# A change to a kernel

A Trainium2 kernel in raw Bass. Each change is traced through the code before it is run; then its result is given, and at the end why.

## The inputs

From the reference program:

~~~python
kernel_name = 'mk_gnn_resnorm_d4_gnn_r16_5ad15f'
~~~

The reference program's inputs, by name, type and shape:

~~~text
x: float32 [3125, 128]
src: int32 [103125]
dst: int32 [103125]
edge_weight: float32 [103125]
L0_gnn_Wq: float32 [128, 128]
L0_gnn_bq: float32 [128]
L0_gnn_Wk: float32 [128, 128]
L0_gnn_bk: float32 [128]
L0_gnn_Wv: float32 [128, 128]
L0_gnn_bv: float32 [128]
L0_gnn_Wo: float32 [128, 128]
L0_gnn_bo: float32 [128]
L0_gnn_ln1_g: float32 [128]
L0_gnn_ln1_b: float32 [128]
L0_gnn_W1: float32 [128, 512]
L0_gnn_b1: float32 [512]
L0_gnn_W2: float32 [512, 128]
L0_gnn_b2: float32 [128]
L0_gnn_ln2_g: float32 [128]
L0_gnn_ln2_b: float32 [128]
L1_gnn_W_self: float32 [2, 128, 128]
L1_gnn_b_self: float32 [2, 128]
L1_gnn_W_neigh: float32 [2, 128, 128]
L1_gnn_b_neigh: float32 [2, 128]
L1_gnn_layer_bias: float32 [2, 128]
L1_gnn_W_agg: float32 [128, 128]
L1_gnn_b_agg: float32 [128]
L2_gnn_W1l: float32 [128, 128]
L2_gnn_b1l: float32 [128]
L2_gnn_W1r: float32 [128, 128]
L2_gnn_b1r: float32 [128]
L2_gnn_a1: float32 [4, 32]
L2_gnn_c1: float32 [128]
L2_gnn_g1: float32 [128]
L2_gnn_be1: float32 [128]
L2_gnn_W2l: float32 [128, 128]
L2_gnn_b2l: float32 [128]
L2_gnn_W2r: float32 [128, 128]
L2_gnn_b2r: float32 [128]
L2_gnn_a2: float32 [4, 32]
L2_gnn_c2: float32 [128]
L2_gnn_g2: float32 [128]
L2_gnn_be2: float32 [128]
L2_gnn_W3l: float32 [128, 128]
L2_gnn_b3l: float32 [128]
L2_gnn_W3r: float32 [128, 128]
L2_gnn_b3r: float32 [128]
L2_gnn_a3: float32 [1, 128]
L2_gnn_c3: float32 [128]
L2_gnn_g3: float32 [128]
L2_gnn_be3: float32 [128]
L3_gnn_W: float32 [128, 128]
L3_gnn_b: float32 [128]
L3_gnn_gamma: float32 [128]
L3_gnn_beta: float32 [128]
~~~

## The kernel

This version passes the check below. Parts that the changes do not touch are left out, as marked.

~~~python
from contextlib import ExitStack
import concourse.bass as bass
import concourse.mybir as mybir
F32 = mybir.dt.float32
I32 = mybir.dt.int32
ALU = mybir.AluOpType
ACT = mybir.ActivationFunctionType
X_AXIS = mybir.AxisListType.X
P = 128
N_NODES = 3125
N_EDGES = 103125
D = 128
BLOCKS = -(-N_NODES // P)
GROUP = 4
WIDE = GROUP * D
GROUPS = -(-BLOCKS // GROUP)
BLOCKS_PAD = GROUPS * GROUP
NODES_PAD = BLOCKS_PAD * P
FULL_BLOCKS = N_NODES // P
LAST_NODES = N_NODES - FULL_BLOCKS * P
CHUNKS = -(-N_EDGES // P)
BODY = 16
TURNS = -(-(CHUNKS + BLOCKS - 1) // BODY)
STEPS = TURNS * BODY
STEP_GROUPS = STEPS // GROUP
BODY_GROUPS = BODY // GROUP
HALF = BODY // 2
STEP_COLS = -(-STEPS // P)
STEPS_PAD = STEP_COLS * P
EDGES_PER_ROW = CHUNKS + 2
TABLE_CHUNKS = EDGES_PER_ROW
FULL_ROWS = N_EDGES // EDGES_PER_ROW
LAST_EDGES = N_EDGES - FULL_ROWS * EDGES_PER_ROW
NO_NODE = 2 * 4096
EXTRA = 9
COLUMNS = 8 * 512
PARTS = 3
PART_COLS = PARTS * EXTRA
PART_WIDE = 128
EXTRA_SPLIT = 10
EXTRA_AT = BLOCKS * D
EXTRA_REST_AT = 7 * 512
assert EXTRA_AT + (EXTRA_SPLIT - 1) * PART_COLS + PART_WIDE <= EXTRA_REST_AT
assert EXTRA_REST_AT + (BLOCKS - EXTRA_SPLIT - 1) * PART_COLS + PART_WIDE <= COLUMNS
BIG = 1e30
SLOPE = 0.2
LN_EPS = 1e-5
class Count:
    def __init__(self, sem):
        self.sem, self.base = sem, 0
    def at(self, n):
        return n + self.base
    def advance(self, n):
        self.base += n
class Builder:
    def __init__(self, nc, ctx, ins, out):
        self.nc, self.ctx, self.ins, self.out = nc, ctx, ins, out
        self.counts = {}
        self.names = 0
    def sb(self, ctx, name, shape, dt=F32):
        self.names += 1
        return ctx.enter_context(self.nc.sbuf_tensor(f"{name}_{self.names}", shape, dt))
    def dram(self, name, shape, dt=F32):
        return self.nc.dram_tensor(f"scratch_{name}", shape, dt).ap()
    def fresh(self):
        self.names += 1
        return self.names
    def count(self, name):
        if name not in self.counts:
            self.counts[name] = Count(self.ctx.enter_context(self.nc.semaphore(f"s_{name}")))
        return self.counts[name]
    def bank(self, b):
        return self.ps[:, b * 512:(b + 1) * 512]
class Chain:
    def __init__(self, eng, count):
        self.eng, self.count, self.n = eng, count, 0
    def __call__(self, ins):
        self.n += 1
        ins.then_inc(self.count.sem, 1)
        self.eng.wait_ge(self.count.sem, self.count.at(self.n))
def rows_of(vec, n):
    return bass.AP(tensor=vec.tensor, offset=vec.offset, ap=[[0, P], [1, n]])
def node_rows(table, lo, width):
    return table.rearrange("(b p) w -> p b w", p=P)[:, :, lo:lo + width]
def over_groups(t):
    return t.rearrange("p (k d) -> p k d", d=D)
def node_sweeps(B, steps):
    place, made = {}, {"tensor": 0, "vector": 0, "scalar": 0, "sync": 0}
    for name, eng, after, emit in steps:
# ... lines 90 to 97 left out
                def one(g):
                    for a in after:
                        producer, sweep = place[a]
                        eng.wait_ge(sems[producer].sem, sems[producer].at(sweep * GROUPS + 1) + g)
                    emit(eng, g).then_inc(sems[which].sem, 16 if which == "sync" else 1)
# ... lines 103 to 114 left out
def grp(t, g, width=WIDE):
    return t[:, bass.ds(g * width, width)]
def store_step(name, table, lo, src, after):
    return (name, "sync", after, lambda eng, g: eng.dma_start(
        node_rows(table, lo, D)[:, g * GROUP:(g + 1) * GROUP, :], over_groups(grp(src, g))))
def transpose_steps(B, name, src, dst, after):
    def turn(eng, g):
        for k in range(GROUP):
            c = g * WIDE + k * D
            ins = eng.transpose(B.ps[:, c:c + D], src[:, c:c + D], B.ident[:, :])
        return ins
    def keep(eng, g):
        return eng.activation(grp(dst, g), grp(B.ps, g), ACT.Copy)
    return [(name + ".turn", "tensor", after, turn), (name, "scalar", [name + ".turn"], keep)]
def matmul_step(name, B, parts, after):
    def mm(eng, g):
        for k in range(GROUP):
            c = g * WIDE + k * D
            for j, (xt, w) in enumerate(parts):
                ins = eng.matmul(B.ps[:, c:c + D], xt[:, c:c + D], w,
                                 start=(j == 0), stop=(j == len(parts) - 1))
        return ins
    return (name, "tensor", after, mm)
def add_row_step(name, dst, src, row, op, after):
    def f(eng, g):
        r = row[:, :].rearrange("p (o d) -> p o d", o=1).to_broadcast([P, GROUP, D])
        return eng.tensor_tensor(over_groups(grp(dst, g)), over_groups(grp(src, g)), r, op)
    return (name, "vector", after, f)
def add_step(name, dst, a, b, after, op=ALU.add):
    return (name, "vector", after, lambda eng, g: eng.tensor_tensor(grp(dst, g), grp(a, g), grp(b, g), op))
def scale_heads_step(name, dst, src, factor, heads, after):
    n = GROUP * heads
    def f(eng, g):
        s = grp(factor, g, n).rearrange("p (m o) -> p m o", o=1).to_broadcast([P, n, D // heads])
        return eng.tensor_tensor(grp(dst, g).rearrange("p (m d) -> p m d", m=n),
                                 grp(src, g).rearrange("p (m d) -> p m d", m=n), s, ALU.mult)
    return (name, "vector", after, f)
def leaky_step(name, dst, src, after):
    return (name, "vector", after, lambda eng, g: eng.scalar_tensor_tensor(
        out=grp(dst, g), in0=grp(src, g), scalar=SLOPE, in1=grp(src, g), op0=ALU.mult, op1=ALU.max))
def layernorm_steps(B, name, dst, src, after, gamma=None, beta=None):
    st, mv, rs = B.ln_stats, B.ln_mean_var, B.ln_rstd
    def stats(eng, g):
        for k in range(GROUP):
            ins = eng.bn_stats(st[:, bass.ds((g * GROUP + k) * 6, 6)], src[:, bass.ds(g * WIDE + k * D, D)])
        return ins
    def aggregate(eng, g):
        for k in range(GROUP):
            ins = eng.bn_aggr(mv[:, bass.ds((g * GROUP + k) * 2, 2)], st[:, bass.ds((g * GROUP + k) * 6, 6)])
        return ins
    def root(eng, g):
        var = grp(mv, g, GROUP * 2).rearrange("p (k c) -> p k c", c=2)[:, :, 1]
        return eng.activation(grp(rs, g, GROUP), var, ACT.Sqrt, bias=B.eps[:, 0:1])
    def inverse(eng, g):
        return eng.reciprocal(grp(rs, g, GROUP), grp(rs, g, GROUP))
    def block_of(g, k):
        return (bass.ds(g * WIDE + k * D, D), mv[:, bass.ds((g * GROUP + k) * 2, 1)],
                rs[:, bass.ds(g * GROUP + k, 1)])
    def normalise(eng, g):
        for k in range(GROUP):
            c, mean, rstd = block_of(g, k)
            ins = eng.tensor_scalar(dst[:, c], src[:, c], mean, rstd, ALU.subtract, ALU.mult)
        return ins
    def centre(eng, g):
        for k in range(GROUP):
            c, mean, _ = block_of(g, k)
            ins = eng.scalar_tensor_tensor(out=dst[:, c], in0=src[:, c], scalar=mean, in1=gamma[:, :],
                                           op0=ALU.subtract, op1=ALU.mult)
        return ins
    def scale(eng, g):
        for k in range(GROUP):
            c, _, rstd = block_of(g, k)
            ins = eng.scalar_tensor_tensor(out=dst[:, c], in0=dst[:, c], scalar=rstd, in1=beta[:, :],
                                           op0=ALU.mult, op1=ALU.add)
        return ins
# ... lines 190 to 199 left out
def load(B, pairs):
    landed = B.count("load")
    with B.nc.Block() as block:
        @block.sync
        def _(eng):
            for dst, src in pairs:
                eng.dma_start(dst, src, allow_slow_non_contiguous=True).then_inc(landed.sem, 16)
            eng.wait_ge(landed.sem, landed.at(16 * len(pairs)))
    landed.advance(16 * len(pairs))
def store(B, pairs):
    load(B, pairs)
def turn_weights(B, pairs):
    pe, act = B.count("turn_pe"), B.count("turn_act")
    with B.nc.Block() as block:
        @block.tensor
        def _(eng):
            for j, (_, src) in enumerate(pairs):
                eng.transpose(B.ps[:, j * 512:j * 512 + D], src, B.ident[:, :]).then_inc(pe.sem, 1)
        @block.scalar
        def _(eng):
            for j, (dst, _) in enumerate(pairs):
                eng.wait_ge(pe.sem, pe.at(j + 1))
                eng.activation(dst, B.ps[:, j * 512:j * 512 + D], ACT.Copy).then_inc(act.sem, 1)
    pe.advance(len(pairs))
    act.advance(len(pairs))
def backwards(row):
    return row[:, ::-1]
def sort_edges_if_needed(B, tab, dst_f, step_f, ones):
# ... lines 228 to 232 left out
    ve, pe, dma = B.count("edge_ve"), B.count("edge_pe"), B.count("edge_dma")
    token, wait_holder = B.count("sort_token").sem, B.count("sort_wait_holder").sem
    moved_in = [B.count(f"sort_moved{j}").sem for j in range(5)]
    with ExitStack() as ctx:
# ... lines 237 to 240 left out
        before, after = B.sb(ctx, "before", [P, P]), B.sb(ctx, "after", [P, P])
# ... lines 242 to 244 left out
        edge_p, key, count, rank, total, later, place = (
            B.sb(ctx, n, [P, 1]) for n in ("edge_p", "key", "count", "rank", "total", "later", "place"))
# ... lines 247 to 250 left out
        with nc.Block() as block:
            @block.sync
            def _(eng):
                eng.wait_ge(ve.sem, ve.at(1))
                flat = tab["dst"].tensor
                eng.dma_start(follow[0:P - 1, :], bass.AP(tensor=flat, offset=1, ap=[[EDGES_PER_ROW, P - 1], [1, EDGES_PER_ROW]])
                              ).then_inc(dma.sem, 16)
                eng.dma_start(follow[P - 1:P, 0:EDGES_PER_ROW - 1],
                              bass.AP(tensor=flat, offset=1 + (P - 1) * EDGES_PER_ROW,
                                      ap=[[EDGES_PER_ROW, 1], [1, EDGES_PER_ROW - 1]])).then_inc(dma.sem, 16)
            @block.vector
            def _(eng):
                link = Chain(eng, ve)
                link(eng.memset(follow[:, :], NO_NODE))
                eng.memset(zero[:, :], 0.0)
                eng.wait_ge(dma.sem, dma.at(32))
                link(eng.tensor_tensor(falls[:, :], follow[:, :], dst_f[:, :], ALU.is_lt))
                link(eng.tensor_reduce(n_falls[:, :], falls[:, :], X_AXIS, ALU.add))
                eng.tensor_copy(edge_p[:, :], step_f[:, 0:1])
                eng.tensor_scalar(before[:, :], B.iota[:, :], step_f[:, 0:1], None, ALU.is_lt)
                eng.tensor_scalar(after[:, :], B.iota[:, :], step_f[:, 0:1], None, ALU.is_gt)
                eng.wait_ge(pe.sem, pe.at(1))
                link(eng.tensor_scalar(flag[:, :], B.ps[:, 0:1], 1.0, None, ALU.min))
            @block.tensor
            def _(eng):
                eng.wait_ge(ve.sem, ve.at(3))
                eng.matmul(B.ps[:, 0:1], ones[:, :], n_falls[:, :], start=True, stop=True).then_inc(pe.sem, 1)
        ve.advance(4)
        pe.advance(1)
        dma.advance(32)
        def tt(dst, a, b, op):
            return ("vector", 1, lambda e, c: e.tensor_tensor(dst[:, :], a[:, :], b[:, :], op))
        def ts(dst, a, s1, s2, op1, op2=None):
            return ("vector", 1, lambda e, c: e.tensor_scalar(dst[:, :], a[:, :], s1, s2, op1, *([op2] if op2 else [])))
        def total_of(dst, src):
            return ("vector", 1, lambda e, c: e.tensor_reduce(dst[:, :], src[:, :], X_AXIS, ALU.add))
        def dma_step(make):
            return ("sync", 16, lambda e, c: e.dma_start(*make(c), allow_slow_non_contiguous=True))
        def scatter(table, index, src):
            return ("gpsimd", 1, lambda e, c: e.indirect_dma_start(
                table[:, :], bass.IndirectOffsetOnAxis(ap=index[:, 0:1], axis=0), src[:, :], None))
        def chunk_of(k, c):
            return tab[k][bass.ds(c, 1), :]
# ... lines 294 to 366 left out
def lay_out_edges(B):
# ... lines 368 to 372 left out
    L = STEPS * P
    B.keys = B.dram("keys", [L + 2, 1])
    keys = B.keys.tensor
    flat = {"src": ins["src"], "dst": ins["dst"], "w": ins["edge_weight"]}
    with ExitStack() as ctx:
# ... lines 378 to 396 left out
        key = B.sb(ctx, "key", [P, STEP_COLS, P])
# ... lines 398 to 402 left out
        ve, po, pe, dma = (B.count(n) for n in ("edge_ve", "edge_po", "edge_pe", "edge_dma"))
# ... lines 404 to 406 left out
        with nc.Block() as block:
            @block.vector
            def _(eng):
                eng.memset(full["src"][:, :], 0)
                eng.memset(full["dst"][:, :], NO_NODE)
                eng.memset(full["w"][:, :], 0.0)
                eng.memset(ones[:, :], 1.0)
                eng.memset(B.x[:, :], 0.0)
                eng.memset(B.eps[:, :], LN_EPS)
                eng.memset(B.zeros[:, :], 0.0)
                eng.memset(halo[:, 0:1], BIG)
                eng.memset(halo[:, 1:2], -2.0 * NO_NODE * BIG)
                eng.memset(B.ident[:, :], 0.0).then_inc(ve.sem, 1)
            @block.gpsimd
            def _(eng):
                eng.iota(iota_i[:, :], [[1, P]], base=0, channel_multiplier=0)
                eng.iota(step_i[:, :], [[P, STEP_COLS]], base=0, channel_multiplier=1)
                eng.iota(block_i[:, :], [[1, BLOCKS - 1]], base=1, channel_multiplier=0)
                eng.wait_ge(ve.sem, ve.at(1))
                eng.affine_select(out=B.ident[:, :], in_=B.ident[:, :], compare_op=ALU.not_equal, fill=1.0,
                                  base=0, pattern=[[-1, P]], channel_multiplier=1)
# ... lines 428 to 459 left out
        with nc.Block() as block:
            @block.vector
            def _(eng):
# ... lines 463 to 468 left out
                with eng.Fori(0, BLOCKS - 1) as b:
                    eng.wait_ge(ve.sem, ve.at(3) + b)
                    eng.tensor_scalar(junk[:, :], dst_f[:, :], first_step[:, bass.ds(b, 1)], 0.0, ALU.is_lt,
                                      ALU.add, accum_out=below[:, bass.ds(b, 1)]).then_inc(ve.sem, 1)
                eng.wait_ge(pe.sem, pe.at(1))
                link.n += BLOCKS - 1
# ... lines 475 to 486 left out
                link(eng.tensor_copy(chunk_i[:, :], chunk_f[:, :]))
                link(eng.tensor_scalar(base_f[:, :], block_f[:, :], float(P), None, ALU.mult))
            @block.tensor
            def _(eng):
                eng.wait_ge(ve.sem, ve.at(3 + BLOCKS - 1))
                eng.matmul(B.ps[:, 0:BLOCKS - 1], ones[:, :], below[:, :], start=True, stop=True).then_inc(pe.sem, 1)
        ve.advance(3 + BLOCKS - 1 + 10)
        pe.advance(1)
        sort_edges_if_needed(B, tab, dst_f, step_f, ones)
        with nc.Block() as block:
            @block.gpsimd
            def _(eng):
                n = 0
                for k in tab:
                    for c in range(STEP_COLS):
                        eng.indirect_dma_start(rows[k][:, c, :], None, tab[k][:, :],
                                               bass.IndirectOffsetOnAxis(ap=chunk_i[:, c:c + 1], axis=0)
                                               ).then_inc(gat.sem, 16)
                        n += 1
                eng.dma_start(block_of_step.rearrange("(c p) -> p c", p=P), block_f[:, :],
                              allow_slow_non_contiguous=True).then_inc(gat.sem, 16)
                n += 1
                eng.wait_ge(gat.sem, gat.at(16 * n))
        gat.advance(16 * (3 * STEP_COLS + 1))
        with nc.Block() as block:
            @block.sync
            def _(eng):
                eng.dma_start(reg_f[:, :], block_of_step.rearrange("(o s) -> o s", o=1)).then_inc(dma.sem, 16)
                eng.wait_ge(ve.sem, ve.at(4))
                for c in range(STEP_COLS):
                    m = min(P, STEPS - c * P)
                    eng.dma_start(bass.AP(tensor=keys, offset=1 + c * P * P, ap=[[P, m], [1, P]]),
                                  key[0:m, c, :]).then_inc(dma.sem, 16)
                eng.wait_ge(dma.sem, dma.at(16 * (1 + STEP_COLS)))
                for c in range(STEP_COLS):
                    m = min(P, STEPS - c * P)
                    eng.dma_start(key_next[0:m, c, :],
                                  bass.AP(tensor=keys, offset=2 + c * P * P, ap=[[P, m], [1, P]])).then_inc(dma.sem, 16)
            @block.vector
            def _(eng):
                link = Chain(eng, ve)
                eng.tensor_copy(src_f[:, :, :], rows["src"][:, :, :])
                eng.memset(key_next[:, :, :], 0.0)
                base = base_f[:, :].rearrange("p (c o) -> p c o", o=1).to_broadcast([P, STEP_COLS, P])
                link(eng.tensor_tensor(local[:, :, :], rows["dst"][:, :, :], base, ALU.subtract))
                link(eng.tensor_scalar(local[:, :, :], local[:, :, :], -0.5, P - 0.5, ALU.max, ALU.min))
                link(eng.tensor_tensor(key[:, :, :], local[:, :, :], base, ALU.add))
                link(eng.tensor_scalar(key[:, :, :], key[:, :, :], -BIG, None, ALU.mult))
                eng.wait_ge(dma.sem, dma.at(16 * (1 + 2 * STEP_COLS)))
                link(eng.tensor_tensor(key_next[:, :, :], key[:, :, :], key_next[:, :, :], ALU.not_equal))
                columns = B.columns[:, :].rearrange("p (i c s) -> p i c s", c=2, s=BODY)
                of_block = reg_f[:, 0:STEPS].rearrange("p (i s) -> p i s", s=BODY)
                beyond = far[:, 0:STEPS].rearrange("p (i s) -> p i s", s=BODY)
                link(eng.tensor_scalar(columns[:, :, 0, :], of_block, float(D), None, ALU.mult))
                link(eng.tensor_scalar(beyond, of_block, float(EXTRA_SPLIT),
                                       float(EXTRA_REST_AT - EXTRA_AT - EXTRA_SPLIT * PART_COLS), ALU.is_ge, ALU.mult))
                link(eng.tensor_scalar(of_block, of_block, float(PART_COLS), float(EXTRA_AT), ALU.mult, ALU.add))
                link(eng.tensor_tensor(columns[:, :, 1, :], of_block, beyond, ALU.add))
            @block.tensor
            def _(eng):
                eng.wait_ge(ve.sem, ve.at(2))
                for j, t in enumerate((src_f, local, rows["w"])):
                    if j == 2:
                        eng.wait_ge(act.sem, act.at(1))
                    for c in range(STEP_COLS):
                        at = (j % 2) * 1024 + c * P
                        ins = eng.transpose(B.ps[:, at:at + P], t[:, c, :], B.ident[:, :])
                    ins.then_inc(pe.sem, 1)
                eng.wait_ge(act.sem, act.at(2))
                eng.wait_ge(ve.sem, ve.at(5))
                for c in range(STEP_COLS):
                    ins = eng.transpose(B.ps[:, 1024 + c * P:1024 + (c + 1) * P], key_next[:, c, :], B.ident[:, :])
                ins.then_inc(pe.sem, 1)
            @block.scalar
            def _(eng):
                for j, t in enumerate((B.edge_src, B.edge_local, B.edge_weight, B.edge_last)):
                    eng.wait_ge(pe.sem, pe.at(j + 1))
                    at = (j % 2) * 1024
                    eng.activation(t[:, :], B.ps[:, at:at + STEPS_PAD], ACT.Copy).then_inc(act.sem, 1)
        ve.advance(9)
        dma.advance(16 * (1 + 2 * STEP_COLS))
        pe.advance(4)
        act.advance(4)
def one_hot(B, eng, dst, step):
    loc = B.edge_local[:, bass.ds(step, GROUP)].rearrange("p (k o) -> p k o", o=1).to_broadcast([P, GROUP, P])
    io = B.iota[:, :].rearrange("p (o n) -> p o n", o=1).to_broadcast([P, GROUP, P])
    return eng.tensor_tensor(dst, io, loc, ALU.is_equal)
class ColumnRegisters:
    def __init__(self, B, eng, with_extras=False):
        self.B, self.eng, self.tables = B, eng, 2 if with_extras else 1
        self.regs = [eng.alloc_register(f"column{B.fresh()}") for j in range(self.tables * BODY)]
    def load(self, turn):
        self.eng.load(self.regs, self.B.columns[0:1, bass.ds(turn * (2 * BODY), self.tables * BODY)])
        top = (BLOCKS - 1) * D, COLUMNS - PART_WIDE
        values = [self.eng.snap(r, donate=True, min_val=0, max_val=top[j // BODY]) for j, r in enumerate(self.regs)]
        return values[:BODY], values[BODY:]
    def free(self):
        for r in self.regs:
            self.eng.free_register(r)
def gather_rows(B, eng, slots, table, width, s, sems):
    eng.indirect_dma_start(slots[:, s * width:(s + 1) * width], None, table,
                           bass.IndirectOffsetOnAxis(ap=B.index_ring[:, s:s + 1], axis=0)
                           ).then_inc(sems[s].sem, 16)
def clear_sums(B, eng):
    for b in range(8):
        eng.matmul(B.bank(b), B.zeros[:, 0:P], B.zeros[:, :], start=True, stop=True, skip_group_check=True)
def gcn_pass(B, table):
    nc = B.nc
    with ExitStack() as ctx:
# ... lines 596 to 600 left out
        with nc.Block() as block:
            @block.scalar
            def _(eng):
                with eng.Fori(0, TURNS) as i:
                    for h in range(2):
                        eng.wait_ge(used.sem, used.at(h + 1) + i * 2)
                        eng.activation(B.index_ring[:, h * HALF:(h + 1) * HALF],
                                       B.edge_src[:, bass.ds(i * BODY + h * HALF, HALF)], ACT.Copy
                                       ).then_inc(index.sem, 1)
            @block.gpsimd
            def _(eng):
                with eng.Fori(0, TURNS) as i:
                    for h in range(2):
                        eng.wait_ge(index.sem, index.at(h + 1) + i * 2)
                        eng.sem_inc(wait_holder.sem, 1)
                        for s in range(h * HALF, (h + 1) * HALF):
                            gather_rows(B, eng, rows, table, D, s, landed)
            @block.vector
            def _(eng):
                with eng.Fori(0, TURNS) as i:
                    for h in range(2):
                        eng.wait_ge(used.sem, used.at(h + 1) + i * 2)
                        for s in range(h * HALF, (h + 1) * HALF):
                            t = i * BODY + s
                            ins = eng.tensor_scalar(hot[:, s, :], B.iota[:, :], B.edge_local[:, bass.ds(t, 1)],
                                                    B.edge_weight[:, bass.ds(t, 1)], ALU.is_equal, ALU.mult)
                        ins.then_inc(hot_made.sem, 1)
            @block.tensor
# ... lines 629 to 649 left out
def score_pass(B, table, width, heads, queries, att, logits):
    nc = B.nc
    dim = D // heads
    with ExitStack() as ctx:
# ... lines 654 to 663 left out
        def group_rows(q, lo):
            return rows[:, q * GROUP * width:(q + 1) * GROUP * width].rearrange(
                "p (k w) -> p k w", w=width)[:, :, lo:lo + D]
        with nc.Block() as block:
            @block.gpsimd
            def _(eng):
                with eng.Fori(0, TURNS) as i:
                    for h in range(2):
                        eng.wait_ge(index.sem, index.at(h + 1) + i * 2)
                        for q in range(2 * h, 2 * h + 2):
                            eng.wait_ge(kept[q].sem, kept[q].at(0) + i * 16)
                            eng.sem_inc(wait_holder.sem, 1)
                            for s in range(q * GROUP, (q + 1) * GROUP):
                                gather_rows(B, eng, rows, table, width, s, landed)
            @block.sync
            def _(eng):
                with eng.Fori(0, TURNS) as i:
                    for q in range(BODY_GROUPS):
                        for s in range(q * GROUP, (q + 1) * GROUP):
                            eng.wait_ge(landed[s].sem, landed[s].at(16) + i * 16)
                        eng.dma_start(over_groups(B.spool[bass.ds((i * BODY_GROUPS + q) * P, P), :]),
                                      group_rows(q, width - D)).then_inc(kept[q].sem, 16)
                for q in range(BODY_GROUPS):
                    eng.wait_ge(kept[q].sem, kept[q].at(16 * TURNS))
# ... lines 688 to 702 left out
            def _(eng):
                eng.sem_inc(zed.sem, BODY_GROUPS * per)
                def make_hot(n, slot):
                    eng.wait_ge(turned.sem, turned.at(1) + n)
                    one_hot(B, eng, hot[:, slot, :, :], n * GROUP).then_inc(hot_made.sem, 1)
                make_hot(0, 0)
                with eng.Fori(0, TURNS) as i:
                    for q in range(BODY_GROUPS):
# ... lines 711 to 718 left out
                        def then(j, ins):
                            ins.then_inc(zed.sem, 1)
                            eng.wait_ge(zed.sem, done + (j + 1))
                        out = logits[:, bass.ds(n * (GROUP * heads), GROUP * heads)]
                        if att is None:
                            then(0, eng.tensor_tensor(over_groups(zz), over_groups(query), group_rows(q, 0), ALU.mult))
                        else:
                            then(0, eng.tensor_tensor(over_groups(zz), over_groups(query), group_rows(q, 0), ALU.add))
                            then(1, eng.scalar_tensor_tensor(out=zz, in0=zz, scalar=SLOPE, in1=zz,
                                                             op0=ALU.mult, op1=ALU.max))
                            a = att[:, :].rearrange("p (o d) -> p o d", o=1).to_broadcast([P, GROUP, D])
                            then(2, eng.tensor_tensor(over_groups(zz), over_groups(zz), a, ALU.mult))
                        eng.tensor_reduce(out, zz.rearrange("p (m d) -> p m d", d=dim), X_AXIS, ALU.add
                                          ).then_inc(zed.sem, 1)
# ... lines 733 to 736 left out
                columns = ColumnRegisters(B, eng)
                with eng.Fori(0, TURNS) as i:
                    sum_at, _ = columns.load(i)
                    for q in range(BODY_GROUPS):
                        n = i * BODY_GROUPS + q
                        eng.wait_ge(hot_made.sem, hot_made.at(1) + n)
                        for k in range(GROUP):
                            ins = eng.transpose(B.ps[:, (q % 2) * 512 + k * P:(q % 2) * 512 + (k + 1) * P],
                                                hot[:, q % 2, k, :], B.ident[:, :])
                        ins.then_inc(turned.sem, 1)
                        eng.wait_ge(hot_kept.sem, hot_kept.at(1) + n)
                        eng.wait_ge(zed.sem, zed.at((BODY_GROUPS - 1) * per) + n * per)
                        for k in range(GROUP):
                            at = (2 + q % 2) * 512 + k * D
                            ins = eng.matmul(B.ps[:, at:at + D], hot_t[:, q % 2, k * P:(k + 1) * P],
                                             queries[:, bass.ds(sum_at[q * GROUP + k], D)],
                                             start=True, stop=True)
                        ins.then_inc(asked.sem, 1)
                columns.free()
        for c in landed:
            c.advance(16 * TURNS)
        for c in kept:
            c.advance(16 * TURNS)
        index.advance(2 * TURNS)
        hot_made.advance(STEP_GROUPS + 1)
        turned.advance(STEP_GROUPS + 2)
        hot_kept.advance(STEP_GROUPS)
        asked.advance(STEP_GROUPS + 2)
        zed.advance((STEP_GROUPS + BODY_GROUPS) * per)
def segment_softmax(B, heads, scale, logits, extra, with_max):
    nc = B.nc
    slices = min(P // heads, 64)
    R = heads * slices
    per_slice = STEPS // slices
    L = per_slice * P
    batch = per_slice // 13
    n_batch = per_slice // batch
    BW = batch * P
    keys = B.keys.tensor
    with ExitStack() as ctx:
        lt = B.sb(ctx, "lt", [R, L])
        fw = B.sb(ctx, "fw", [R, L])
        key = B.sb(ctx, "keyrow", [R, L + 2])
        reset = B.sb(ctx, "reset", [R, L + 1], mybir.dt.bfloat16)
        ends = B.sb(ctx, "ends", [R, 4])
        row = B.sb(ctx, "row", [1, 4 * R + 1])
        open_f = B.sb(ctx, "open_f", [1, R + 1])
        open_b = B.sb(ctx, "open_b", [1, R + 1])
        pen = B.sb(ctx, "pen", [1, 2 * R])
        carry_row = B.sb(ctx, "carry_row", [1, 2 * R])
        carry = B.sb(ctx, "carry", [R, 2])
        stage = B.sb(ctx, "stage", [P, 2, batch * R])
        pe, act, ve, dma, staged = (B.count(n) for n in ("seg_pe", "seg_act", "seg_ve", "seg_dma", "seg_staged"))
        lg = logits[:, 0:STEPS * heads].rearrange("p (s t h) -> p t h s", s=slices, h=heads)
        ex = extra[:, :].rearrange("p (s t c) -> p t c s", s=slices, c=EXTRA)
        chain_n = 17
        ops = 2 if with_max else 1
        with nc.Block() as block:
            @block.sync
            def _(eng):
                for h in range(heads):
                    eng.dma_start(key[h * slices:(h + 1) * slices, :],
                                  bass.AP(tensor=keys, offset=0, ap=[[L, slices], [1, L + 2]])).then_inc(dma.sem, 16)
            @block.tensor
            def _(eng):
                for j in range(n_batch):
                    if j >= 7:
                        eng.wait_ge(act.sem, act.at(j - 6))
                    eng.wait_ge(staged.sem, staged.at(j + 1))
                    for m in range(batch):
                        at = (j % 7) * 512 + m * P
                        ins = eng.transpose(B.ps[0:R, at:at + P],
                                            stage[:, j % 2, m * R:(m + 1) * R], B.ident[:, :])
                    ins.then_inc(pe.sem, 1)
                eng.wait_ge(ve.sem, ve.at(4))
                eng.wait_ge(act.sem, act.at(n_batch))
                for c in range(4):
                    ins = eng.transpose(B.ps[0:1, c * 128:c * 128 + R], ends[:, c:c + 1], B.ident[0:R, 0:R])
                ins.then_inc(pe.sem, 1)
                eng.wait_ge(ve.sem, ve.at(12))
                for c in range(2):
                    ins = eng.transpose(B.ps[0:R, 512 + c:512 + c + 1], carry_row[:, c * R:(c + 1) * R],
                                        B.ident[0:1, 0:1])
                ins.then_inc(pe.sem, 1)
                eng.wait_ge(ve.sem, ve.at(chain_n))
                for j in range(n_batch):
                    if j >= 7:
                        eng.wait_ge(ve.sem, ve.at(chain_n + (j - 6) * ops))
                    for m in range(batch):
                        at = (j % 7) * 512 + m * P
                        g = j * batch + m
                        ins = eng.transpose(B.ps[:, at:at + R], lt[:, g * P:(g + 1) * P], B.ident[0:R, 0:R])
                    ins.then_inc(pe.sem, 1)
            @block.scalar
            def _(eng):
                for j in range(n_batch):
                    eng.wait_ge(pe.sem, pe.at(j + 1))
                    eng.activation(lt[:, j * BW:(j + 1) * BW], B.ps[0:R, (j % 7) * 512:(j % 7) * 512 + BW],
                                   ACT.Copy).then_inc(act.sem, 1)
                for j in range(n_batch):
                    t = slice(j * batch, (j + 1) * batch)
                    eng.wait_ge(ve.sem, ve.at(chain_n + (j + 1) * ops))
                    eng.activation(ex[:, t, 0:heads, :], lg[:, t, :, :], ACT.Exp, scale=scale
                                   ).then_inc(act.sem, 1)
            @block.vector
            def _(eng):
                link = Chain(eng, ve)
                eng.memset(open_f[:, 0:1], -BIG)
                eng.memset(open_b[:, R:R + 1], -BIG)
                eng.memset(row[:, 4 * R:4 * R + 1], -BIG)
                if not with_max:
                    eng.memset(extra[:, :].rearrange("p (t c) -> p t c", c=EXTRA)[:, :, heads:EXTRA], 1.0)
                for j in range(n_batch):
                    if j >= 2:
                        eng.wait_ge(pe.sem, pe.at(j - 1))
                    eng.tensor_copy(stage[:, j % 2, :].rearrange("p (t h s) -> p t h s", t=batch, h=heads),
                                    lg[:, j * batch:(j + 1) * batch, :, :]).then_inc(staged.sem, 1)
                eng.wait_ge(dma.sem, dma.at(16 * heads))
                link(eng.tensor_tensor(reset[:, :], key[:, 1:L + 2], key[:, 0:L + 1], ALU.subtract))
                eng.tensor_tensor(ends[:, 2:3], key[:, L:L + 1], key[:, 1:2], ALU.subtract)
                eng.tensor_copy(ends[:, 3:4], reset[:, 0:1])
                eng.wait_ge(act.sem, act.at(n_batch))
                link(eng.tensor_tensor_scan(fw[:, :], reset[:, 0:L], lt[:, :], -BIG, ALU.add, ALU.max))
                link(eng.tensor_tensor_scan(backwards(lt[:, :]), backwards(reset[:, 1:L + 1]), backwards(fw[:, :]),
                                            -BIG, ALU.add, ALU.max))
                eng.tensor_copy(ends[:, 0:1], fw[:, L - 1:L])
                link(eng.tensor_copy(ends[:, 1:2], lt[:, 0:1]))
                eng.wait_ge(pe.sem, pe.at(n_batch + 1))
                link(eng.tensor_copy(row[:, 0:4 * R].rearrange("p (c r) -> p c r", c=4),
                                     B.ps[0:1, 0:512].rearrange("p (c r) -> p c r", c=4)[:, :, 0:R]))
                fwd_end, bwd_end, through, going_on = (row[:, c * R:(c + 1) * R] for c in range(4))
                going_on_next = row[:, 3 * R + 1:4 * R + 1]
                link(eng.tensor_tensor(pen[:, 0:R], going_on, through, ALU.add))
                link(eng.tensor_tensor(pen[:, R:2 * R], going_on_next, through, ALU.add))
                link(eng.tensor_tensor_scan(open_f[:, 1:R + 1], pen[:, 0:R], fwd_end, -BIG, ALU.add, ALU.max))
                link(eng.tensor_tensor_scan(backwards(open_b[:, 0:R]), backwards(pen[:, R:2 * R]),
                                            backwards(bwd_end), -BIG, ALU.add, ALU.max))
                link(eng.tensor_tensor(carry_row[:, 0:R], open_f[:, 0:R], going_on, ALU.add))
                link(eng.tensor_tensor(carry_row[:, R:2 * R], open_b[:, 1:R + 1], going_on_next, ALU.add))
                link(eng.tensor_scalar(carry_row[:, :], carry_row[:, :], -BIG, None, ALU.max))
                eng.wait_ge(pe.sem, pe.at(n_batch + 2))
                link(eng.tensor_copy(carry[:, :], B.ps[0:R, 512:514]))
                link(eng.tensor_scalar(fw[:, :], key[:, 1:L + 1], key[:, 1:2], None, ALU.subtract))
                link(eng.scalar_tensor_tensor(out=lt[:, :], in0=fw[:, :], scalar=carry[:, 0:1], in1=lt[:, :],
                                              op0=ALU.add, op1=ALU.max))
                link(eng.tensor_scalar(fw[:, :], key[:, 1:L + 1], -1.0, key[:, L:L + 1], ALU.mult, ALU.add))
                link(eng.scalar_tensor_tensor(out=lt[:, :], in0=fw[:, :], scalar=carry[:, 1:2], in1=lt[:, :],
                                              op0=ALU.add, op1=ALU.max))
                assert link.n == chain_n
                last = B.edge_last[:, 0:STEPS].rearrange("p (s t o) -> p t o s", s=slices, o=1)
                for j in range(n_batch):
                    eng.wait_ge(pe.sem, pe.at(n_batch + 3 + j))
                    t = slice(j * batch, (j + 1) * batch)
                    top = B.ps[:, (j % 7) * 512:(j % 7) * 512 + 512].rearrange(
                        "p (t q) -> p t q", q=P)[:, 0:batch, 0:R].rearrange("p t (h s) -> p t h s", h=heads)
                    if with_max:
                        eng.tensor_tensor(ex[:, t, heads:2 * heads, :], top,
                                          last[:, t, :, :].to_broadcast([P, batch, heads, slices]),
                                          ALU.mult).then_inc(ve.sem, 1)
                    eng.tensor_tensor(lg[:, t, :, :], lg[:, t, :, :], top, ALU.subtract).then_inc(ve.sem, 1)
        pe.advance(2 * n_batch + 2)
        act.advance(2 * n_batch)
        ve.advance(chain_n + n_batch * ops)
        dma.advance(16 * heads)
        staged.advance(n_batch)
def value_pass(B, heads, extra, extra_width):
    nc = B.nc
    dim = D // heads
    BF16 = mybir.dt.bfloat16
    with ExitStack() as ctx:
        vals = B.sb(ctx, "vals", [P, BODY_GROUPS, WIDE])
        hot = B.sb(ctx, "vhot", [P, BODY_GROUPS, GROUP, P])
        hot_b = B.sb(ctx, "vhot_b", [P, BODY_GROUPS, GROUP, P], BF16)
        mix = B.sb(ctx, "mix", [P, BODY_GROUPS, WIDE])
        parts = B.sb(ctx, "parts", [P, BODY_GROUPS, GROUP, PART_WIDE], BF16)
        rest = B.sb(ctx, "rest", [P, BODY_GROUPS, GROUP, EXTRA])
        loaded = [B.count(f"loaded{q}") for q in range(BODY_GROUPS)]
        mixed, used, hot_made, halved, split = (B.count(n) for n in ("mixed", "used", "vhot", "halved", "split"))
        blank = B.count("blank")
        def extras_of(n):
            return extra[:, bass.ds(n * (GROUP * EXTRA), GROUP * EXTRA)].rearrange(
                "p (k c) -> p k c", c=EXTRA)[:, :, 0:extra_width]
        def part(q, j):
            return parts[:, q, :, j * EXTRA:j * EXTRA + extra_width]
        with nc.Block() as block:
            @block.sync
            def _(eng):
                with eng.Fori(0, TURNS) as i:
                    for q in range(BODY_GROUPS):
                        n = i * BODY_GROUPS + q
                        eng.wait_ge(mixed.sem, mixed.at(1) + n)
                        eng.dma_start(vals[:, q, :], B.spool[bass.ds(n * P, P), :]).then_inc(loaded[q].sem, 16)
            @block.scalar
            def _(eng):
                eng.wait_ge(blank.sem, blank.at(1))
                with eng.Fori(0, TURNS) as i:
                    for q in range(BODY_GROUPS):
                        n = i * BODY_GROUPS + q
                        eng.wait_ge(used.sem, used.at(1) + n)
                        eng.activation(part(q, 0), extras_of(n), ACT.Copy).then_inc(halved.sem, 1)
                        eng.wait_ge(hot_made.sem, hot_made.at(1) + n)
                        eng.activation(hot_b[:, q, :, :], hot[:, q, :, :], ACT.Copy).then_inc(halved.sem, 1)
                        eng.wait_ge(split.sem, split.at(1) + n * 2)
                        eng.activation(part(q, 1), rest[:, q, :, 0:extra_width], ACT.Copy).then_inc(halved.sem, 1)
            @block.gpsimd
            def _(eng):
                with eng.Fori(0, TURNS) as i:
                    for q in range(BODY_GROUPS):
                        n = i * BODY_GROUPS + q
                        eng.wait_ge(halved.sem, halved.at(1) + n * 3)
                        eng.tensor_tensor(rest[:, q, :, 0:extra_width], extras_of(n), part(q, 0), ALU.subtract
                                          ).then_inc(split.sem, 1)
                        eng.wait_ge(halved.sem, halved.at(3) + n * 3)
                        eng.tensor_tensor(part(q, 2), rest[:, q, :, 0:extra_width], part(q, 1), ALU.subtract
                                          ).then_inc(split.sem, 1)
            @block.vector
            def _(eng):
# ... lines 954 to 956 left out
                with eng.Fori(0, TURNS) as i:
                    for q in range(BODY_GROUPS):
# ... lines 959 to 965 left out
                        eng.tensor_tensor(mix[:, q, :].rearrange("p (k h d) -> p k h d", k=GROUP, h=heads),
                                          vals[:, q, :].rearrange("p (k h d) -> p k h d", k=GROUP, h=heads),
                                          f, ALU.mult).then_inc(mixed.sem, 1)
            @block.tensor
            def _(eng):
# ... lines 971 to 998 left out
    for at, lo, hi in ((EXTRA_AT, 0, EXTRA_SPLIT), (EXTRA_REST_AT, EXTRA_SPLIT, BLOCKS)):
# ... lines 1000 to 1008 left out
    def program(which):
        def run(eng):
            for n, (e, emit) in enumerate(ops):
                if e == which:
                    if n:
                        eng.wait_ge(done.sem, done.at(n))
                    emit(eng).then_inc(done.sem, 1)
        return run
# ... lines 1017 to 1020 left out
def extras(B, lo, hi):
    return B.extra_sums[:, :, lo:hi]
def attention_layer(B):
# ... lines 1024 to 1027 left out
    with ExitStack() as ctx:
# ... lines 1029 to 1070 left out
        def hidden_mm(c):
            return lambda eng, g: eng.matmul(B.bank(g), w1[:, c * D:(c + 1) * D],
                                             tr[:, g * WIDE:(g + 1) * WIDE], start=True, stop=True)
        def hidden_relu(c):
            return lambda eng, g: eng.activation(grp(h1[c], g), grp(B.ps, g), ACT.Relu, bias=b1[:, c:c + 1])
        steps = [scale_heads_step("agg", agg, B.ps, inv, heads, [])]
        steps += transpose_steps(B, "aggt", agg, tr, ["agg"])
# ... lines 1078 to 1082 left out
        before = "ht"
# ... lines 1084 to 1095 left out
def gcn_layers(B):
# ... lines 1097 to 1099 left out
    with ExitStack() as ctx:
        h, agg, tr, trx = (B.sb(ctx, n, [P, GROUPS * WIDE]) for n in ("h", "gagg", "gtr", "gtrx"))
        raw = {k: B.sb(ctx, k, [P, D]) for k in ("self0", "self1", "neigh0", "neigh1", "out")}
        wt = {k: B.sb(ctx, k + "_t", [P, D]) for k in raw}
        bias = {l: [B.sb(ctx, f"bias{l}{j}", [P, D]) for j in range(3)] for l in range(layers)}
        b_out = B.sb(ctx, "b_out", [P, D])
        load(B, [(raw["self0"][:, :], ins["L1_gnn_W_self"][0]), (raw["self1"][:, :], ins["L1_gnn_W_self"][1]),
                 (raw["neigh0"][:, :], ins["L1_gnn_W_neigh"][0]), (raw["neigh1"][:, :], ins["L1_gnn_W_neigh"][1]),
                 (raw["out"][:, :], ins["L1_gnn_W_agg"]), (b_out[:, :], rows_of(ins["L1_gnn_b_agg"], D))]
             + [(bias[l][j][:, :], rows_of(ins["L1_gnn_" + n][l], D))
                for l in range(layers) for j, n in enumerate(("b_self", "b_neigh", "layer_bias"))])
        turn_weights(B, [(wt[k][:, :], raw[k][:, :]) for k in raw])
        vector_work(B, [("vector", lambda e, l=l, j=j: e.tensor_tensor(bias[l][0][:, :], bias[l][0][:, :],
                                                                       bias[l][j][:, :], ALU.add))
                        for l in range(layers) for j in (1, 2)])
        cur = B.x
        for l in range(layers):
# ... lines 1117 to 1121 left out
            steps += [matmul_step("mm", B, [(trx, wt[f"self{l}"][:, :]), (tr, wt[f"neigh{l}"][:, :])], ["aggt", "xt"]),
                      add_row_step("pre", agg, B.ps, bias[l][0], ALU.add, ["mm"]),
                      leaky_step("h", h, agg, ["pre"])]
            if l < layers - 1:
# ... lines 1126 to 1134 left out
def gatv2_layers(B):
    table = B.dram("gat", [NODES_PAD, D])
    with ExitStack() as ctx:
# ... lines 1138 to 1146 left out
        for layer, heads in ((1, 4), (2, 4), (3, 1)):
            wt = weights[layer]
            cur = B.x if layer == 1 else h
            with ExitStack() as lctx:
                own = B.sb(lctx, "own", [P, BLOCKS_PAD * heads])
                with ExitStack() as tctx:
                    tr, z = (B.sb(tctx, n, [P, GROUPS * WIDE]) for n in ("gat_tr", "gat_z"))
                    steps = transpose_steps(B, "xt", cur, tr, [])
                    steps += [matmul_step("lmm", B, [(tr, wt["Wl"][:, :])], ["xt"]),
# ... lines 1156 to 1159 left out
                              leaky_step("lz", z, z, ["z"]),
                              add_row_step("az", z, z, wt["a"], ALU.mult, ["lz"]),
                              ("own", "vector", ["az"], lambda eng, g: eng.tensor_reduce(
                                  grp(own, g, GROUP * heads), grp(z, g).rearrange("p (m d) -> p m d", d=D // heads),
# ... lines 1164 to 1175 left out
                def by_node(t):
                    return t[:, :].rearrange("p (b h) -> p b h", h=heads)
                def vv(dst, a, b, op):
                    return ("vector", lambda e: e.tensor_tensor(dst, a, b, op))
                vector_work(B, [
                    ("vector", lambda e: e.tensor_scalar(none[:, :], B.degree[:, :], 0.5, -BIG, ALU.is_lt, ALU.mult)),
                    vv(by_node(top), extras(B, heads, 2 * heads), none[:, :].rearrange("p (b o) -> p b o", o=1)
                       .to_broadcast([P, BLOCKS_PAD, heads]), ALU.add),
                    vv(new[:, :], top[:, :], own[:, :], ALU.max),
                    vv(we[:, :], top[:, :], new[:, :], ALU.subtract),
                    vv(ws[:, :], own[:, :], new[:, :], ALU.subtract),
                    ("scalar", lambda e: e.activation(we[:, :], we[:, :], ACT.Exp)),
                    ("scalar", lambda e: e.activation(ws[:, :], ws[:, :], ACT.Exp)),
                    vv(by_node(tot), extras(B, 0, heads), by_node(we), ALU.mult),
                    vv(tot[:, :], tot[:, :], ws[:, :], ALU.add),
                    ("vector", lambda e: e.reciprocal(tot[:, :], tot[:, :])),
                    vv(we[:, :], we[:, :], tot[:, :], ALU.mult),
                    vv(ws[:, :], ws[:, :], tot[:, :], ALU.mult),
                ])
                steps = [scale_heads_step("e", h, B.ps, we, heads, []),
# ... lines 1196 to 1226 left out
def build(nc, ins, out):
    with ExitStack() as ctx:
        B = Builder(nc, ctx, ins, out)
        B.ps = ctx.enter_context(nc.psum_tensor("sums", [P, 8 * 512], F32))
        B.x = B.sb(ctx, "x", [P, GROUPS * WIDE])
        B.ident = B.sb(ctx, "ident", [P, P])
        B.zeros = B.sb(ctx, "zeros", [P, 512], mybir.dt.bfloat16)
        B.iota = B.sb(ctx, "iota", [P, P])
        B.eps = B.sb(ctx, "eps", [P, 1])
        B.edge_src, B.edge_local, B.edge_weight, B.edge_last = (
            B.sb(ctx, n, [P, STEPS_PAD]) for n in ("edge_src", "edge_local", "edge_weight", "edge_last"))
        B.index_ring = B.sb(ctx, "index_ring", [P, BODY], I32)
        B.columns = B.sb(ctx, "columns", [1, STEPS * 2], mybir.dt.uint16)
        B.ln_stats = B.sb(ctx, "ln_stats", [P, BLOCKS_PAD * 6])
        B.ln_mean_var = B.sb(ctx, "ln_mean_var", [P, BLOCKS_PAD * 2])
        B.ln_rstd = B.sb(ctx, "ln_rstd", [P, BLOCKS_PAD])
        B.degree, B.degree_1, B.inv_degree, B.root_degree = (
            B.sb(ctx, n, [P, BLOCKS_PAD]) for n in ("degree", "degree_1", "inv_degree", "root_degree"))
        B.extra_sums = B.sb(ctx, "extra_sums", [P, BLOCKS_PAD, EXTRA])
        B.spool = B.dram("spool", [STEP_GROUPS * P, WIDE])
        B.gcn_table = B.dram("gcn", [NODES_PAD, D])
# ... lines 1248 to 1252 left out
def kernel(**inputs):
# ... lines 1254 to 1258 left out
    for name, value in inputs.items():
        a = np.ascontiguousarray(value)
        arrays["in_" + name] = a
        handles[name] = nc.dram_tensor("in_" + name, a.shape, mybir.dt.from_np(a.dtype), kind="ExternalInput").ap()
    out = nc.dram_tensor("out", (N_NODES, D), F32, kind="ExternalOutput").ap()
# ... lines 1264 to 1267 left out
~~~

## The check

Each version is built for the chip and then run in the instruction-level simulator with its race detector on. The run must end, and the outputs must be finite and agree with the reference within bounds. A version can fail by a data race, a semaphore race, a deadlock, NaN or inf, wrong values, a read of memory that it has not written, or a refusal by the build. The simulator fills memory that was never written with NaN and refuses most reads of bytes that still belong to an earlier tile. The race detector takes semaphore waits and drains, with what follows from them, as order. Queue order serves between TensorE's matmuls and transposes, except in the row-tile case below; on another engine it does not order a compute instruction's write after an earlier compute instruction's read, whatever the distance. It also counts as data races, when nothing orders them, two engines on one PSUM bank and 32-partition quadrant, reads included; two matmuls from different row tiles of one tiling mode into one bank and quadrant; and two Pool instructions in which different Q7 cores both read or both write the same 16 partitions, the cores being counted from each operand's start partition. A wait on an engine's compute instruction covers its earlier compute instructions. Most reads of SBUF or PSUM bytes last written under another tensor's name are refused, padding included.

## Change 1, to the kernel above

~~~diff
--- before.py
+++ after.py
@@ -779,6 +779,7 @@
         key = B.sb(ctx, "keyrow", [R, L + 2])
         reset = B.sb(ctx, "reset", [R, L + 1], mybir.dt.bfloat16)
         ends = B.sb(ctx, "ends", [R, 4])
+        end_keys = B.sb(ctx, "end_keys", [R, 2])
         row = B.sb(ctx, "row", [1, 4 * R + 1])
         open_f = B.sb(ctx, "open_f", [1, R + 1])
         open_b = B.sb(ctx, "open_b", [1, R + 1])
@@ -789,7 +790,7 @@
         pe, act, ve, dma, staged = (B.count(n) for n in ("seg_pe", "seg_act", "seg_ve", "seg_dma", "seg_staged"))
         lg = logits[:, 0:STEPS * heads].rearrange("p (s t h) -> p t h s", s=slices, h=heads)
         ex = extra[:, :].rearrange("p (s t c) -> p t c s", s=slices, c=EXTRA)
-        chain_n = 17
+        chain_n = 15
         ops = 2 if with_max else 1
         with nc.Block() as block:
             @block.sync
@@ -833,6 +834,11 @@
                     eng.wait_ge(pe.sem, pe.at(j + 1))
                     eng.activation(lt[:, j * BW:(j + 1) * BW], B.ps[0:R, (j % 7) * 512:(j % 7) * 512 + BW],
                                    ACT.Copy).then_inc(act.sem, 1)
+                eng.wait_ge(ve.sem, ve.at(3))
+                eng.activation(fw[:, :], key[:, 1:L + 1], ACT.Identity, bias=end_keys[:, 0:1]).then_inc(act.sem, 1)
+                eng.wait_ge(act.sem, act.at(n_batch + 1))
+                eng.activation(key[:, 1:L + 1], key[:, 1:L + 1], ACT.Identity, bias=end_keys[:, 1:2], scale=-1.0
+                               ).then_inc(act.sem, 1)
                 for j in range(n_batch):
                     t = slice(j * batch, (j + 1) * batch)
                     eng.wait_ge(ve.sem, ve.at(chain_n + (j + 1) * ops))
@@ -855,6 +861,8 @@
                 link(eng.tensor_tensor(reset[:, :], key[:, 1:L + 2], key[:, 0:L + 1], ALU.subtract))
                 eng.tensor_tensor(ends[:, 2:3], key[:, L:L + 1], key[:, 1:2], ALU.subtract)
                 eng.tensor_copy(ends[:, 3:4], reset[:, 0:1])
+                eng.tensor_scalar(end_keys[:, 0:1], key[:, 1:2], -1.0, None, ALU.mult)
+                eng.tensor_copy(end_keys[:, 1:2], key[:, L:L + 1])
                 eng.wait_ge(act.sem, act.at(n_batch))
                 link(eng.tensor_tensor_scan(fw[:, :], reset[:, 0:L], lt[:, :], -BIG, ALU.add, ALU.max))
                 link(eng.tensor_tensor_scan(backwards(lt[:, :]), backwards(reset[:, 1:L + 1]), backwards(fw[:, :]),
@@ -876,11 +884,11 @@
                 link(eng.tensor_scalar(carry_row[:, :], carry_row[:, :], -BIG, None, ALU.max))
                 eng.wait_ge(pe.sem, pe.at(n_batch + 2))
                 link(eng.tensor_copy(carry[:, :], B.ps[0:R, 512:514]))
-                link(eng.tensor_scalar(fw[:, :], key[:, 1:L + 1], key[:, 1:2], None, ALU.subtract))
+                eng.wait_ge(act.sem, act.at(n_batch + 1))
                 link(eng.scalar_tensor_tensor(out=lt[:, :], in0=fw[:, :], scalar=carry[:, 0:1], in1=lt[:, :],
                                               op0=ALU.add, op1=ALU.max))
-                link(eng.tensor_scalar(fw[:, :], key[:, 1:L + 1], -1.0, key[:, L:L + 1], ALU.mult, ALU.add))
-                link(eng.scalar_tensor_tensor(out=lt[:, :], in0=fw[:, :], scalar=carry[:, 1:2], in1=lt[:, :],
+                eng.wait_ge(act.sem, act.at(n_batch + 2))
+                link(eng.scalar_tensor_tensor(out=lt[:, :], in0=key[:, 1:L + 1], scalar=carry[:, 1:2], in1=lt[:, :],
                                               op0=ALU.add, op1=ALU.max))
                 assert link.n == chain_n
                 last = B.edge_last[:, 0:STEPS].rearrange("p (s t o) -> p t o s", s=slices, o=1)
@@ -895,7 +903,7 @@
                                           ALU.mult).then_inc(ve.sem, 1)
                     eng.tensor_tensor(lg[:, t, :, :], lg[:, t, :, :], top, ALU.subtract).then_inc(ve.sem, 1)
         pe.advance(2 * n_batch + 2)
-        act.advance(2 * n_batch)
+        act.advance(2 * n_batch + 2)
         ve.advance(chain_n + n_batch * ops)
         dma.advance(16 * heads)
         staged.advance(n_batch)
~~~

### Trace

1. The hunks in diff order, all inside `segment_softmax`:
 - a new SBUF tensor `end_keys` [R, 2], fp32;
 - `chain_n` goes from 17 to 15, used in waits on `ve`;
 - the scalar block gains a wait for `ve.at(3)`, an Identity activation writing `fw`, a wait on `act.at(n_batch + 1)`, and an in-place Identity on `key[:, 1:L + 1]`, each raising `act` by 1;
 - the vector block gains two writes to `end_keys`, without increments;
 - the two vector `tensor_scalar` ops into `fw` go; waits on `act` at n_batch+1 and n_batch+2 come in, and the last op now reads `key`;
 - `act.advance` grows by 2.

2. Sizes. CHUNKS = 806, BLOCKS = 25, TURNS = ceil(830/16) = 52, STEPS = 832. For 4 heads: slices 32, R = 128, per_slice 26, L = 3328, batch 2, n_batch 13. For 1 head: slices 64, R = 64, per_slice 13, L = 1664, batch 1, n_batch 13. `end_keys` costs 8 bytes per partition, so space barely moves.

3. Does the link count reach 15? The increments of `ve` are: reset 1, forward scan 2, backward scan 3, `ends[:, 1:2]` 4, row 5, pen 6 and 7, open_f 8, open_b 9, carry_row 10, 11, 12, carry 13, then the two `scalar_tensor_tensor` ops 14 and 15. The assert holds. The tensor engine's waits at 4 and 12 refer to links 4 and 12, which did not move, and `ve.at(chain_n)` = 15 is the last write of `lt`. The last loops wait for chain_n + (j+1)*ops on the scalar side and chain_n + (j-6)*ops on the tensor side, and `ve.advance` uses chain_n too.

4. Does `act` add up? The scalar engine gives 13 increments in its first loop, then 14 and 15, then 13 more for Exp, 28 in all; `act.advance(2 * n_batch + 2)` = 28. The tensor engine's waits on `act` are at j-6 (1 to 6) and at 13, reached by the first loop alone. All increments of `act` in this block come from one engine in order of issue, so no threshold can be met by a different engine's increment.

5. Can a cycle of waits arise? The scalar engine waits on `ve` 3. The vector engine gets there after `act` 13, which the first scalar loop supplies after `pe` 1 to 13, supplied from `staged`. Afterwards the vector engine waits on `act` 14 following carry, which needs `pe` 15, which needs `ve` 12; neither depends on the scalar additions. `act` 14 needs only `ve` 3, and `act` 15 needs only 14. No cycle.

6. Are the operands of the new activations legal and written? `bias=end_keys[:, 0:1]` and `end_keys[:, 1:2]` are [R, 1] pointers in SBUF. Their writers, `eng.tensor_scalar(end_keys[:, 0:1], key[:, 1:2], ...)` and the copy, stand before link 2 on the vector queue, and the scalar wait for 3 covers earlier vector instructions. Both read `key` after `eng.wait_ge(dma.sem, dma.at(16 * heads))`. The Trainium skill's ScalarE page gives func(scale*in + bias), so the results are key - key[1] and key[L] - key, the same as the removed ops.

7. Is the in-place write of `key` ordered after all readers? Vector readers of `key` are link 1, `ends[:, 2:3]` and the `end_keys` ops, all before link 2, covered by `ve` 3. The scalar engine's own first activation reads `key[:, 1:L + 1]`, and `eng.wait_ge(act.sem, act.at(n_batch + 1))` orders its read before the second one's write. The vector reader after that waits for `act` 15. The in-place instruction reads and writes the same elements at the same positions. Closed by those waits.

8. Is the scalar write to all of `fw` ordered after every reader of `fw`? Writers and readers on the vector queue, in order:
 - link 2 writes `fw`;
 - link 3, the backward scan, reads `backwards(fw[:, :])` and raises `ve` to 3;
 - `eng.tensor_copy(ends[:, 0:1], fw[:, L - 1:L])` reads column L-1 and has no increment of its own;
 - `link(eng.tensor_copy(ends[:, 1:2], lt[:, 0:1]))` raises `ve` to 4 and is the first to cover that copy.

9. The scalar block's `eng.wait_ge(ve.sem, ve.at(3))` passes when the backward scan completes. The vector engine itself waits for the same value 3 inside `link` before issuing the `ends[:, 0:1]` copy. So at value 3 both are released: the vector copy reads `fw[:, L - 1:L]` and the scalar activation writes `fw[:, :]`. Column 3327 with 4 heads, or 1663 with 1 head, on R partitions, is common to both.

10. Might something else order the pair? The scalar engine has no further wait between `ve.at(3)` and the activation; `pe` 13 lies before the scans. Nothing from the copy reaches it. The Trainium skill's overview states that engines run in parallel and synchronise only through semaphores. In time the activation would reach its last column late, but elapsed time gives no order to the race detector. The read against write pair remains open.

11. The old version wrote `fw` on the vector engine as link 14, well after link 4's wait covered the copy, so removing it also removed that ordering. The later reader of `fw`, link 14 now, follows `act` 14 and is ordered.

12. `lt`: the scalar engine writes it only in its first loop; the new activations touch `fw`, `key` and `end_keys` only. The first `scalar_tensor_tensor` writes `lt` after links 3 and 4. No new conflict.

13. Weighing: counts, bytes, operands and values all work out. The one fault is the unordered read of `fw[:, L - 1:L]` by vector against the scalar write of `fw`, present on every schedule and in the first call of `segment_softmax`. The bodies left out do not bear on it, since both instructions and every wait between them are printed. The forecast is a data race in SBUF.

Verdict before the run: it fails with a data race (chance of passing: 4 in 100).

### Result

The version failed with a data race.

~~~text
RaceCondition: Single-core race (core 0)
WRITE(fw_112) without proper synchronization with prior op READ(fw_112) which is DVE instruction #739, but this WRITE is only synchronized with DVE instructions through #738.
Prior Instruction I-1864 : DVE TensorCopy wait:S[s_seg_ve]>=3 out=[dt.float32@ends_115_set:[[4, 128], [1, 1]]] in=[dt.float32@fw_112_set+6655:[[6656, 128], [1, 1]]] 
Current Instruction I-1793 : ACT Activation wait:S[s_seg_ve]>=3 out=[dt.float32@fw_112_set:[[6656, 128], [1, 6656]]] in=[dt.float32@keyrow_113_set+1:[[6658, 128], [1, 6656]], dt.float32@end_keys_116_set:[[2, 128], [1, 1]], 1, 0] func=ActivationFunctionType.Identity  update:S[s_seg_act]++1
~~~

## Trying a fix

Step 9 found this fault. DVE instruction #739 (I-1864) is the copy into `ends[:, 0:1]`, reading `fw_112` at offset 6655; ACT I-1793 writes all 6656 columns. Both wait for `s_seg_ve` 3, covering DVE only through #738. The scalar wait must count link 4.

~~~diff
--- before.py
+++ after.py
@@ -835,5 +835,5 @@
                     eng.activation(lt[:, j * BW:(j + 1) * BW], B.ps[0:R, (j % 7) * 512:(j % 7) * 512 + BW],
                                    ACT.Copy).then_inc(act.sem, 1)
-                eng.wait_ge(ve.sem, ve.at(3))
+                eng.wait_ge(ve.sem, ve.at(4))
                 eng.activation(fw[:, :], key[:, 1:L + 1], ACT.Identity, bias=end_keys[:, 0:1]).then_inc(act.sem, 1)
                 eng.wait_ge(act.sem, act.at(n_batch + 1))
~~~

Link 4 follows the copy on the vector queue, so a wait for 4 covers the read of `fw` and everything that 3 covered. Link 4 needs nothing from the new activations, so no cycle arises, and no count or tensor size changes. The in-place write of `key` stays behind its readers. A second, hidden fault, such as a value difference through `ACT.Identity`, is the remaining risk and looks small. Chance of passing: 93 in 100.

The patched version passed the check.

The run confirms that the wait for 4 closes the race and that no second fault lay behind it in the check; it was not run on a chip. The patch cures the fault and keeps the whole change. It gives up the overlap of the first activation with the two small copies after the backward scan. Moving the `ends[:, 0:1]` copy between the two scans would serve too, with the wait left at 3.

## Why change 1 failed

The deciding rule is that a wait on a compute instruction covers the compute work of its engine that precedes the increment it names. It comes from the check; the Trainium skill's overview page adds that engines order each other only through semaphores. Before the change the first later write of `fw` was a vector operation, protected by the waits of link 4 onwards.

On a chip (not run) the order is missing too. But the ScalarE page's 0.833 ns per element puts the overwrite of the last column roughly 5.5 µs after the start, so damage is improbable yet not excluded.

The trace in hindsight. The forecast was right. Steps 8 to 10 decided it. Step 9's "Column 3327 with 4 heads, or 1663 with 1 head" is false for the reported call: the column is 6655. Rows of 6656 elements on 128 partitions mean 8 heads, 16 slices, per_slice 52, batch 4, n_batch still 13, a case that step 2 also omits; its head count stands in left-out lines. Recounted and sound: 15 links, 28 increments of `act`, old link 14 for the first removed write. Step 13's "in the first call" is sound: the pair stands in every call, and the reported waits at 3 are `ve.at(3)` with a base still at 0. The patched version, which differs in the wait alone, settles the doubts about the count, the cycle, and the in-place write of `key`, as far as the check goes.

To carry over. When a write to a shared buffer moves to another engine, list every earlier reader and writer of the bytes on every engine, the old one and, off TensorE or in its row-tile case, the new one included, also those without an increment of their own. For each of these engines, check that the waits and drains before the moved write cover the last of them, and each DMA among them, directly or through a chain of other waits. A direct wait covers it, if it is a compute instruction, when it names the increment of that instruction or of a later compute instruction on the same engine.
